# A change to a kernel

A Trainium2 kernel in Tile for eight cores. Each change is traced through the code before it is run; then its result is given, and at the end why.

## The reference

~~~python
import numpy as np
import jax
import jax.numpy as jnp
def _softmax(x, axis=-1):
    return jax.nn.softmax(x, axis=axis)
def _gelu(x):
    return jax.nn.gelu(x, approximate=True)
def _silu(x):
    return jax.nn.silu(x)
def _sigmoid(x):
    return jax.nn.sigmoid(x)
def _layernorm(x, axis=-1, eps=1e-05):
    m = jnp.mean(x, axis=axis, keepdims=True)
    v = jnp.var(x, axis=axis, keepdims=True)
    return (x - m) / jnp.sqrt(v + eps)
def _scatter_add(tgt, idx, src, axis=0):
    return tgt.at[idx].add(src)
def _segment_sum(src, seg, n):
    return jax.ops.segment_sum(src, seg, n)
kernel_name = 'mk_prb_d1_jaxref_r8_962966'
def setup_float32(seed: int=0):
    np.random.seed(seed)
    _w = jnp.asarray
    def _L0_attn_setup():
        import jax, jax.numpy as jnp
        import numpy as np
        import math
        D_MODEL, N_HEADS, D_K, D_C, D_HR = (128, 8, 128, 32, 32)
        B, S = (4, 256)
        key = jax.random.key(0)
        ks = jax.random.split(key, 17)
        def lin(k, fan_in, fan_out):
            lim = 1.0 / math.sqrt(fan_in)
            kw, kb = jax.random.split(k)
            W = jax.random.uniform(kw, (fan_in, fan_out), jnp.float32, -lim, lim)
            b = jax.random.uniform(kb, (fan_out,), jnp.float32, -lim, lim)
            return (W, b)
        W_DQ, b_DQ = lin(ks[0], D_MODEL, D_C)
        W_UQ, b_UQ = lin(ks[1], D_C, N_HEADS * D_K)
        W_DKV, b_DKV = lin(ks[2], D_MODEL, D_C)
        W_UK, b_UK = lin(ks[3], D_C, N_HEADS * D_K)
        W_UV, b_UV = lin(ks[4], D_C, N_HEADS * D_K)
        W_QR, b_QR = lin(ks[5], D_C, N_HEADS * D_HR)
        W_KR, b_KR = lin(ks[6], D_MODEL, D_HR)
        W_O, b_O = lin(ks[7], N_HEADS * D_K, D_MODEL)
        h_t = jax.random.normal(ks[8], (B, S, D_MODEL), jnp.float32)
        return {'h_t': h_t, 'W_DQ': W_DQ, 'b_DQ': b_DQ, 'W_UQ': W_UQ, 'b_UQ': b_UQ, 'W_DKV': W_DKV, 'b_DKV': b_DKV, 'W_UK': W_UK, 'b_UK': b_UK, 'W_UV': W_UV, 'b_UV': b_UV, 'W_QR': W_QR, 'b_QR': b_QR, 'W_KR': W_KR, 'b_KR': b_KR, 'W_O': W_O, 'b_O': b_O}
    _L0_attn_in = _L0_attn_setup()
    def _L0_ffn_setup():
        import jax, jax.numpy as jnp
        import numpy as np
        B, S, D, E, F, TOP_K = (4, 256, 128, 8, 512, 2)
        key = jax.random.key(0)
        k0, k1, k2, k3 = jax.random.split(key, 4)
        init = lambda k, shape, fan: (jax.random.normal(k, shape, jnp.float32) / np.sqrt(fan)).astype(jnp.float32)
        return {'x': jax.random.normal(k0, (B, S, D), jnp.float32), 'gate_w': init(k1, (D, E), D), 'w1': init(k2, (E, D, F), D), 'b1': jnp.zeros((E, F), jnp.float32), 'w2': init(k3, (E, F, D), F), 'b2': jnp.zeros((E, D), jnp.float32)}
    _L0_ffn_in = _L0_ffn_setup()
    _d = {'L0_attn_h_t': _L0_attn_in['h_t'], 'L0_attn_W_DQ': _L0_attn_in['W_DQ'], 'L0_attn_b_DQ': _L0_attn_in['b_DQ'], 'L0_attn_W_UQ': _L0_attn_in['W_UQ'], 'L0_attn_b_UQ': _L0_attn_in['b_UQ'], 'L0_attn_W_DKV': _L0_attn_in['W_DKV'], 'L0_attn_b_DKV': _L0_attn_in['b_DKV'], 'L0_attn_W_UK': _L0_attn_in['W_UK'], 'L0_attn_b_UK': _L0_attn_in['b_UK'], 'L0_attn_W_UV': _L0_attn_in['W_UV'], 'L0_attn_b_UV': _L0_attn_in['b_UV'], 'L0_attn_W_QR': _L0_attn_in['W_QR'], 'L0_attn_b_QR': _L0_attn_in['b_QR'], 'L0_attn_W_KR': _L0_attn_in['W_KR'], 'L0_attn_b_KR': _L0_attn_in['b_KR'], 'L0_attn_W_O': _L0_attn_in['W_O'], 'L0_attn_b_O': _L0_attn_in['b_O'], 'L0_ffn_gate_w': _L0_ffn_in['gate_w'], 'L0_ffn_w1': _L0_ffn_in['w1'], 'L0_ffn_b1': _L0_ffn_in['b1'], 'L0_ffn_w2': _L0_ffn_in['w2'], 'L0_ffn_b2': _L0_ffn_in['b2']}
    _x0 = _d['L0_attn_h_t']
    _d['L0_attn_h_t'] = jax.random.normal(jax.random.fold_in(jax.random.key(0), 1), (4, 1024, 128), dtype=_x0.dtype)
    del _x0
    return _d
def reference_float32(L0_attn_h_t, L0_attn_W_DQ, L0_attn_b_DQ, L0_attn_W_UQ, L0_attn_b_UQ, L0_attn_W_DKV, L0_attn_b_DKV, L0_attn_W_UK, L0_attn_b_UK, L0_attn_W_UV, L0_attn_b_UV, L0_attn_W_QR, L0_attn_b_QR, L0_attn_W_KR, L0_attn_b_KR, L0_attn_W_O, L0_attn_b_O, L0_ffn_gate_w, L0_ffn_w1, L0_ffn_b1, L0_ffn_w2, L0_ffn_b2):
    def _L0_attn_ref(h_t, W_DQ, b_DQ, W_UQ, b_UQ, W_DKV, b_DKV, W_UK, b_UK, W_UV, b_UV, W_QR, b_QR, W_KR, b_KR, W_O, b_O):
        import jax, jax.numpy as jnp
        import numpy as np
        import math
        D_MODEL, N_HEADS, D_K, D_C, D_HR = (128, 8, 128, 32, 32)
        B, S = (4, 256)
        b, s, _ = h_t.shape
        c_q = h_t @ W_DQ + b_DQ
        c_kv = h_t @ W_DKV + b_DKV
        q_c = (c_q @ W_UQ + b_UQ).reshape(b, s, N_HEADS, D_K).transpose(0, 2, 1, 3)
        k_c = (c_kv @ W_UK + b_UK).reshape(b, s, N_HEADS, D_K).transpose(0, 2, 1, 3)
        v_c = (c_kv @ W_UV + b_UV).reshape(b, s, N_HEADS, D_K).transpose(0, 2, 1, 3)
        q_r = (c_q @ W_QR + b_QR).reshape(b, s, N_HEADS, D_HR).transpose(0, 2, 1, 3)
        k_r = (h_t @ W_KR + b_KR)[:, None, :, :]
        k_r = jnp.broadcast_to(k_r, (b, N_HEADS, s, D_HR))
        q = jnp.concatenate([q_c, q_r], axis=-1)
        k = jnp.concatenate([k_c, k_r], axis=-1)
        scale = 1.0 / math.sqrt(D_K + D_HR)
        scores = jnp.einsum('bhsd,bhtd->bhst', q, k) * scale
        attn = jax.nn.softmax(scores, axis=-1)
        o = jnp.einsum('bhst,bhtd->bhsd', attn, v_c)
        o = o.transpose(0, 2, 1, 3).reshape(b, s, N_HEADS * D_K)
        return o @ W_O + b_O
    def _L0_ffn_ref(x, gate_w, w1, b1, w2, b2):
        import jax, jax.numpy as jnp
        import numpy as np
        B, S, D, E, F, TOP_K = (4, 256, 128, 8, 512, 2)
        b, s, d = x.shape
        e = gate_w.shape[1]
        xf = x.reshape(-1, d)
        t = xf.shape[0]
        logits = xf @ gate_w
        top_w, top_idx = jax.lax.top_k(logits, TOP_K)
        top_w = jax.nn.softmax(top_w.astype(jnp.float32), axis=-1).astype(x.dtype)
        combine = jnp.zeros((t, e), x.dtype).at[jnp.arange(t)[:, None], top_idx].add(top_w)
        h = jax.nn.gelu(jnp.einsum('td,edf->tef', xf, w1) + b1, approximate=False)
        y = jnp.einsum('tef,efd->ted', h, w2) + b2
        out = jnp.einsum('ted,te->td', y, combine)
        return out.reshape(b, s, d)
    x = L0_attn_h_t
    xn = _layernorm(x, axis=-1)
    x = x + _L0_attn_ref(xn, L0_attn_W_DQ, L0_attn_b_DQ, L0_attn_W_UQ, L0_attn_b_UQ, L0_attn_W_DKV, L0_attn_b_DKV, L0_attn_W_UK, L0_attn_b_UK, L0_attn_W_UV, L0_attn_b_UV, L0_attn_W_QR, L0_attn_b_QR, L0_attn_W_KR, L0_attn_b_KR, L0_attn_W_O, L0_attn_b_O) + _L0_ffn_ref(xn, L0_ffn_gate_w, L0_ffn_w1, L0_ffn_b1, L0_ffn_w2, L0_ffn_b2)
    return x
_drawn_inputs = setup_float32
def setup_float32(seed=0):
    import zlib
    import numpy as np
    out = dict(_drawn_inputs(seed))
    spreads = {'L0_ffn_b1': (0.0, 0.8), 'L0_ffn_b2': (0.0, 0.72)}
    factors = {'L0_attn_W_DQ': 8.0,
     'L0_attn_b_DQ': 8.0,
     'L0_attn_W_UQ': 8.0,
     'L0_attn_b_UQ': 8.0,
     'L0_attn_W_DKV': 8.0,
     'L0_attn_b_DKV': 4.722,
     'L0_attn_W_UK': 8.0,
     'L0_attn_b_UK': 64.0,
     'L0_attn_W_UV': 3.744,
     'L0_attn_W_QR': 8.0,
     'L0_attn_b_QR': 8.0,
     'L0_attn_W_KR': 8.0,
     'L0_attn_b_KR': 64.0,
     'L0_attn_b_O': 19.569,
     'L0_attn_b_UV': 6.191}
    for name, (base, spread) in spreads.items():
        noise = np.random.default_rng([zlib.crc32(name.encode()), seed]).standard_normal(out[name].shape)
        drawn = base * np.exp(spread * noise) if base else spread * noise
        out[name] = jnp.asarray(drawn.astype(out[name].dtype))
    for name, factor in factors.items():
        out[name] = (out[name] * factor).astype(out[name].dtype)
    return out
def setup_inputs():
    return {k: jnp.asarray(v).astype(jnp.bfloat16) for k, v in setup_float32(0).items()}
def reference(**inputs):
    out = reference_float32(**{k: v.astype(jnp.float32) for k, v in inputs.items()})
    return jax.tree.map(lambda v: v.astype(jnp.bfloat16), out)
~~~

## The kernel

This version passes the check below.

~~~python
import concourse.bass as bass
import concourse.tile as tile
from concourse import mybir
from concourse.masks import make_identity
F32 = mybir.dt.float32
BF = mybir.dt.bfloat16
FP16 = mybir.dt.float16
AF = mybir.ActivationFunctionType
ALU = mybir.AluOpType
AX = mybir.AxisListType
EN = mybir.EngineType
NH = 8
MSC = 64.0
BIG = 3.0e38
N1 = 12
S1_SLOTS = (3, 4, 5, 6, 7, 8, 9, 11, 13, 15)
def input_shard_spec():
    return {"L0_attn_h_t": (("core_a", "core_b"), None, None)}
def kernel(tc, ins, outs):
    nc = tc.nc
    with (
        tc.sbuf_pool(name="cst", bufs=1) as cst,
        tc.sbuf_pool(name="wrk", bufs=1) as wrk,
        tc.psum_pool(name="ps", bufs=1) as ps,
        tc.manual_schedule(engines={EN.PE, EN.Activation, EN.DVE, EN.Pool, EN.SP}),
    ):
        body(tc, nc, ins, outs[0], cst, wrk, ps)
def body(tc, nc, ins, out, cst, wrk, ps):
    x = ins["L0_attn_h_t"]
    W = {k[8:]: v for k, v in ins.items() if k.startswith("L0_attn_") and k != "L0_attn_h_t"}
    G = {k[7:]: v for k, v in ins.items() if k.startswith("L0_ffn_")}
    def row(v):
        return v[:].rearrange("(o n) -> o n", o=1)
    def big():
        return ps.tile([128, 2, 512], F32, name="big", tag="big", bufs=3)
    def rb(shape, dt=F32):
        return ps.tile(shape, dt, name="rb", tag="rb", bufs=2)
    nc.scalar.preload_act_table(AF.Gelu)
    xa = cst.tile([128, 8, 128], BF, name="xa")
    uqk = cst.tile([65, 1024], BF, name="uqk")
    wk = cst.tile([128, 64], BF, name="wk")
    wqr = cst.tile([33, 256], BF, name="wqr")
    wdq = cst.tile([128, 128], BF, name="wdq")
    cqbb = cst.tile([128, 1], BF, name="cqbb")
    gw = cst.tile([128, 8], BF, name="gw")
    w1 = cst.tile([128, 8, 512], BF, name="w1")
    w2 = cst.tile([128, 8, 4, 128], BF, name="w2")
    b1r = cst.tile([8, 512], BF, name="b1r")
    b2c = cst.tile([33, 128], FP16, name="b2c")
    b2r = cst.tile([8, 128], BF, name="b2r")
    uv = cst.tile([32, 1024], BF, name="uv")
    wo = cst.tile([128, 8, 128], BF, name="wo")
    buvr = cst.tile([8, 128], BF, name="buvr")
    bdkv = cst.tile([128, 1], BF, name="bdkv")
    bo = cst.tile([1, 128], BF, name="bo")
    idb = cst.tile([128, 128], BF, name="idb")
    idh = cst.tile([128, 128], FP16, name="idh")
    idm = cst.tile([128, 128], BF, name="idm")
    make_identity(nc, idb[:])
    nc.gpsimd.memset(cqbb[:], 0.0)
    nc.gpsimd.memset(wdq[:], 0.0)
    nc.scalar.dma_start(out=uqk[0:32, :], in_=W["W_UQ"][:, :])
    nc.scalar.dma_start(out=uqk[33:65, :], in_=W["W_UK"][:, :])
    pid = nc.sync.partition_id()
    half = pid % 2
    xf = x[0]
    nc.sync.dma_start(out=xa[:, 0:4, :], in_=xf[bass.ds(half * 512, 512), :].rearrange("(p t) d -> p t d", p=128))
    nc.sync.dma_start(out=xa[:, 4:8, :], in_=xf[bass.ds((1 - half) * 512, 512), :].rearrange("(p t) d -> p t d", p=128))
    nc.sync.dma_start(out=wk[:, 0:32], in_=W["W_DKV"][:, :])
    nc.sync.dma_start(out=wk[:, 32:64], in_=W["W_KR"][:, :])
    nc.gpsimd.dma_start(out=uqk[32:33, :], in_=row(W["b_UQ"]))
    nc.gpsimd.dma_start(out=wqr[0:32, :], in_=W["W_QR"][:, :])
    nc.gpsimd.dma_start(out=wqr[32:33, :], in_=row(W["b_QR"]))
    nc.gpsimd.dma_start(out=wdq[:, 0:32], in_=W["W_DQ"][:, :])
    for r in (0, 64):
        nc.gpsimd.dma_start(out=cqbb[r : r + 32, :], in_=W["b_DQ"][:].rearrange("(n o) -> n o", o=1))
    nc.gpsimd.dma_start(out=b1r[:], in_=G["b1"][:, :])
    nc.gpsimd.dma_start(out=gw[:], in_=G["gate_w"][:, :])
    for e in (slice(0, 2), slice(2, 5), slice(5, 8)):
        nc.sync.dma_start(out=w1[:, e, :], in_=G["w1"][e].rearrange("e d f -> d e f"))
        nc.sync.dma_start(out=w2[:, e, :, :], in_=G["w2"][e].rearrange("e (p c) d -> p e c d", p=128))
    nc.sync.dma_start(out=uv[:], in_=W["W_UV"][:, :])
    nc.sync.dma_start(out=wo[:], in_=W["W_O"][:, :].rearrange("(h p) d -> p h d", p=128))
    nc.sync.dma_start(out=buvr[:], in_=W["b_UV"][:].rearrange("(h p) -> h p", p=128))
    nc.sync.dma_start(out=b2r[:], in_=G["b2"][:, :])
    nc.sync.dma_start(out=bo[:], in_=row(W["b_O"]))
    for r in range(4):
        nc.sync.dma_start(out=bdkv[32 * r : 32 * r + 32, :], in_=W["b_DKV"][:].rearrange("(n o) -> n o", o=1))
    gts = cst.tile([64, 8, 64], FP16, name="gts")
    nc.vector.memset(gts[:], 0.0)
    combh = cst.tile([128, 4, 33], FP16, name="combh")
    nc.vector.memset(combh[:], 0.0)
    nc.vector.memset(combh[:, :, 32:33], 1.0)
    nc.vector.memset(b2c[:], 0.0)
    nc.vector.tensor_copy(idh[:], idb[:])
    nc.vector.tensor_scalar(idm[:], idb[:], -1.0 / MSC, None, op0=ALU.mult)
    kb = cst.tile([128, 1], F32, name="kb")
    nc.vector.tensor_tensor(kb[:], idb[:, 33:34], idb[:, 97:98], op=ALU.add)
    nc.vector.tensor_scalar(kb[:], kb[:], MSC, None, op0=ALU.mult)
    cqb = cst.tile([128, 1], F32, name="cqb")
    nc.vector.tensor_tensor(cqb[:], idb[:, 32:33], idb[:, 96:97], op=ALU.add)
    mt = cst.tile([128, 16, 128], BF, name="mt")
    nc.vector.memset(mt[:, 0:4, :].rearrange("p a b -> p (a b)"), 0.0)
    cv = cst.tile([128, 8, 33], BF, name="cv")
    def warm(n, w=128):
        wt = rb([128, 512])
        for _ in range(n):
            nc.tensor.matmul(wt[:, 0:w], lhsT=idb[:], rhs=idb[:, 0:w], start=True, stop=True, skip_group_check=True)
    warm(18)
    xn = cst.tile([128, 8, 128], FP16, name="xn")
    xnT = cst.tile([128, 1024], FP16, name="xnT")
    uqkT = cst.tile([128, 8, 66], BF, name="uqkT")
    pt = rb([128, 8, 66], BF)
    for h in range(NH):
        nc.tensor.transpose(pt[:, h, 0:65], uqk[0:65, h * 128 : (h + 1) * 128], idb[0:65, 0:65])
    nc.scalar.copy(uqkT[:, :, 0:65], pt[:, :, 0:65])
    wkT = cst.tile([64, 128], BF, name="wkT")
    pw = rb([64, 128], BF)
    nc.tensor.transpose(pw[:], wk[:], idb[:])
    nc.scalar.copy(wkT[:], pw[:])
    st6 = cst.tile([128, 8, 6], F32, name="st6")
    mv = cst.tile([128, 8, 2], F32, name="mv")
    rs = cst.tile([128, 8], F32, name="rs")
    nh = cst.tile([128, 4], F32, name="nh")
    nc.vector.memset(nh[:], -0.5)
    def stats(t):
        nc.vector.bn_stats(out=st6[:, t, :], in_=xa[:, t, :])
    def aggr(t):
        nc.vector.bn_aggr(out=mv[:, t, :], in_=st6[:, t, :])
    def rstd(g):
        q = slice(4 * g, 4 * g + 4)
        nc.gpsimd.tensor_scalar(rs[:, q], mv[:, q, 1], 1e-5, None, op0=ALU.add)
        nc.gpsimd.tensor_tensor(rs[:, q], rs[:, q], nh[:], op=ALU.pow)
    def norm(t, eng):
        eng.tensor_scalar(xn[:, t, :], xa[:, t, :], mv[:, t, 0:1], rs[:, t : t + 1], op0=ALU.subtract, op1=ALU.mult)
    V, P = nc.vector, nc.gpsimd
    for t in range(4):
        stats(t)
    for t in range(4):
        aggr(t)
    stats(4)
    rstd(0)
    stats(5)
    norm(0, V)
    norm(3, P)
    norm(1, V)
    norm(2, V)
    for t in (6, 7):
        stats(t)
    for t in range(4, 8):
        aggr(t)
    rstd(1)
    b1T = cst.tile([128, 4, 8], F32, name="b1T")
    gt = rb([64, 8, 34])
    for h in range(NH):
        nc.tensor.matmul(gt[0:32, h, 0:33], lhsT=uqkT[:, h, 33:65], rhs=uqkT[:, h, 0:33], start=True, stop=True, skip_group_check=True)
    for h in range(NH):
        nc.tensor.matmul(gt[32:64, h, 0:33], lhsT=wqr[0:33, 32 * h : 32 * h + 32], rhs=idb[0:33, 0:33], start=True, stop=True, skip_group_check=True)
    nc.scalar.copy(gts[:, :, 0:33], gt[:, :, 0:33])
    px = rb([128, 512], FP16)
    for t in range(4):
        nc.tensor.transpose(px[:, t * 128 : (t + 1) * 128], xn[:, t, :], idh[:])
    nc.vector.tensor_copy(xnT[:, 0:512], px[:])
    hp_ = rb([128, 512])
    nc.tensor.matmul(hp_[:], lhsT=wkT[:], rhs=gts[:].rearrange("p h c -> p (h c)"), start=True, stop=True)
    hk = cst.tile([128, 512], FP16, name="hk")
    nc.scalar.mul(hk[:], hp_[:], 1.0 / float(160.0) ** 0.5)
    norm(4, V)
    norm(6, P)
    norm(5, V)
    norm(7, P)
    pb = rb([128, 4, 8], BF)
    for c in range(4):
        nc.tensor.transpose(pb[:, c, :], b1r[:, c:512:4], idb[0:8, 0:8])
    nc.scalar.copy(b1T[:], pb[:])
    nc.gpsimd.tensor_copy(wdq[:, 64:96], wdq[:, 0:32])
    nc.gpsimd.tensor_tensor(cqb[:], cqb[:], cqbb[:], op=ALU.add)
    cq = cst.tile([128, 512], FP16, name="cq")
    kp = cst.tile([128, 4, 1024], FP16, name="kp")
    units = [(st, p) for st in range(4) for p in range(4)]
    pms, qms, pts, ss, us, fin, hts = {}, {}, {}, {}, {}, {}, {}
    def keys_mm(p):
        pk = big()
        for g in range(2):
            nc.tensor.matmul(pk[:, g, :], lhsT=hk[:, p * 128 : (p + 1) * 128], rhs=xnT[:, g * 512 : (g + 1) * 512], start=True, stop=True)
        return pk
    def keys(p):
        pk = keys_mm(p)
        nc.scalar.activation(kp[:, p, :].rearrange("p (g t) -> p g t", g=2), pk[:], AF.Identity, bias=kb[:, 0:1])
    def s1_step(k):
        st, p = units[k // 2]
        g, u = k % 2, k // 2
        s = big()
        for a in range(2):
            r = slice(64 * a, 64 * a + 64)
            nc.tensor.matmul(s[:, a, :], lhsT=cq[r, st * 128 : (st + 1) * 128], rhs=kp[r, p, g * 512 : (g + 1) * 512], start=True, stop=True)
        if k % 4 == 0:
            pms[u // 2] = wrk.tile([128, 2, 2, 2], F32, name="pm", tag="pm", bufs=4)
        pm = pms[u // 2]
        nc.vector.tensor_reduce(out=pm[:, u % 2, g, :], in_=s[:], axis=AX.X, op=ALU.max)
        if k % 4 == 3:
            nc.vector.tensor_tensor(mt[:, u - 1 : u + 1, 33:128:64], pm[:, :, 0, :], pm[:, :, 1, :], op=ALU.max)
    def caq(i):
        pq = rb([128, 2, 128])
        for b in range(2):
            nc.tensor.matmul(pq[:, b, :], lhsT=mt[:, 2 * i + b, :], rhs=idm[:], start=True, stop=True, skip_group_check=True)
        st = i // 2
        qm = wrk.tile([128, 2, 128], FP16, name="qm", tag="qm", bufs=4)
        nc.vector.tensor_tensor(qm[:], pq[:], cq[:, st * 128 : (st + 1) * 128].unsqueeze(1).to_broadcast([128, 2, 128]), op=ALU.add)
        qms[2 * i], qms[2 * i + 1] = qm[:, 0, :], qm[:, 1, :]
    def up(h):
        e = h // 2
        ph = big()
        for b in range(2):
            c = 2 * (h % 2) + b
            nc.tensor.matmul(ph[:, b, :], lhsT=w1[:, e, c:512:4], rhs=xnT[:, 0:512], start=True, stop=True)
        for b in range(2):
            c = 2 * (h % 2) + b
            ht = wrk.tile([128, 512], BF, name="ht", tag="ht", bufs=14)
            nc.scalar.activation(ht[:], ph[:, b, :], AF.Gelu, bias=b1T[:, c, e : e + 1])
            hts[e, c] = ht
    lg = cst.tile([128, 4, 8], F32, name="lg")
    top = cst.tile([128, 4, 8], F32, name="top")
    sel = cst.tile([128, 4, 8], F32, name="sel")
    mid = cst.tile([128, 4], F32, name="mid")
    comb = cst.tile([128, 4, 8], F32, name="comb")
    combT = cst.tile([33, 512], FP16, name="combT")
    acc = cst.tile([128, 4, 128], F32, name="acc")
    pys = {}
    def down(h):
        e = h // 2
        if h % 2 == 0:
            pys[e] = rb([128, 4, 128])
        py = pys[e]
        for t in (2 * (h % 2), 2 * (h % 2) + 1):
            for c in range(4):
                nc.tensor.matmul(py[:, t, :], lhsT=hts[e, c][:, t * 128 : (t + 1) * 128], rhs=w2[:, e, c, :], start=(c == 0), stop=(c == 3), skip_group_check=True)
    def down_comb(e):
        yw = wrk.tile([128, 4, 128], F32, name="yw", tag="yw", bufs=2)
        nc.vector.tensor_tensor(yw[:], pys[e][:], comb[:, :, e].unsqueeze(2).to_broadcast([128, 4, 128]), op=ALU.mult)
        nc.gpsimd.tensor_tensor(acc[:], acc[:], yw[:], op=ALU.add)
    def gate_mm():
        pg = rb([128, 4, 8])
        for t in range(4):
            nc.tensor.matmul(pg[:, t, :], lhsT=xnT[:, t * 128 : (t + 1) * 128], rhs=gw[:], start=True, stop=True, skip_group_check=True)
        nc.vector.tensor_copy(lg[:], pg[:])
    def router_a():
        for t in range(4):
            nc.vector.max(out=top[:, t, :], in_=lg[:, t, :])
        nc.vector.tensor_tensor(mid[:], top[:, :, 0], top[:, :, 1], op=ALU.add)
        nc.vector.memset(top[:, :, 2:8], BIG)
        nc.vector.tensor_scalar(mid[:], mid[:], 0.5, None, op0=ALU.mult)
        for t in range(4):
            nc.vector.match_replace(out=sel[:, t, :], in_to_replace=top[:, t, :], in_values=lg[:, t, :], imm_value=-BIG)
        nc.vector.tensor_tensor(comb[:], lg[:], mid[:].unsqueeze(2).to_broadcast([128, 4, 8]), op=ALU.subtract)
    def router_b():
        nc.scalar.activation(comb[:], comb[:], AF.Tanh)
        nc.gpsimd.tensor_scalar(sel[:], sel[:], -BIG, None, op0=ALU.is_equal)
        nc.gpsimd.tensor_scalar(comb[:], comb[:], 0.5, 0.5, op0=ALU.mult, op1=ALU.add)
        nc.gpsimd.tensor_tensor(comb[:], comb[:], sel[:], op=ALU.mult)
        nc.gpsimd.tensor_copy(combh[:, :, 0:8], comb[:])
    def router_T():
        pcT = rb([33, 512], FP16)
        for t in range(4):
            nc.tensor.transpose(pcT[:, t * 128 : (t + 1) * 128], combh[:, t, :], idh[:])
        nc.scalar.copy(combT[:], pcT[:])
    def values():
        pv = rb([128, 8, 32])
        for t in range(8):
            nc.tensor.matmul(pv[:, t, :], lhsT=xnT[:, t * 128 : (t + 1) * 128], rhs=wk[:, 0:32], start=True, stop=True, skip_group_check=True)
        nc.scalar.copy(cv[:, :, 0:32], pv[:])
    up(0)
    pq = rb([128, 512])
    nc.tensor.matmul(pq[:], lhsT=wdq[:], rhs=xnT[:, 0:512], start=True, stop=True)
    nc.vector.tensor_scalar(cq[:], pq[:], cqb[:, 0:1], None, op0=ALU.add)
    px = rb([128, 512], FP16)
    for t in range(4):
        nc.tensor.transpose(px[:, t * 128 : (t + 1) * 128], xn[:, 4 + t, :], idh[:])
    nc.vector.tensor_copy(xnT[:, 512:1024], px[:])
    pk = keys_mm(0)
    nc.vector.tensor_scalar(kp[:, 0, 0:512], pk[:, 0, :], kb[:, 0:1], None, op0=ALU.add)
    nc.scalar.activation(kp[:, 0, 512:1024], pk[:, 1, :], AF.Identity, bias=kb[:, 0:1])
    up(1)
    s1_step(0)
    nc.gpsimd.memset(cv[:], 1.0)
    nc.gpsimd.memset(mt[:, 4:16, :].rearrange("p a b -> p (a b)"), 0.0)
    nc.gpsimd.tensor_copy(acc[:], xa[:, 0:4, :])
    gate_mm()
    s1_step(1)
    router_a()
    k = 2
    extra = {2: [lambda: keys(1)], 3: [router_b], 4: [lambda: keys(2)], 6: [lambda: keys(3)], 10: [router_T], 12: [values]}
    for h in range(2, 20):
        if h < 16:
            up(h)
        if 0 <= h - 3 < 16:
            down(h - 3)
        for f in extra.get(h, []):
            f()
        if k < N1 and h in S1_SLOTS:
            s1_step(k)
            k += 1
        if h >= 4 and h % 2 == 0 and h <= 18:
            down_comb((h - 4) // 2)
    uvT = cst.tile([128, 8, 32], BF, name="uvT")
    buvT = cst.tile([128, 8], BF, name="buvT")
    wvo = cst.tile([128, 2, 128], FP16, name="wvo")
    def outw1():
        pu = rb([128, 9, 32], BF)
        for h in range(NH):
            nc.tensor.transpose(pu[:, h, :], uv[:, h * 128 : (h + 1) * 128], idb[0:32, 0:32])
        nc.tensor.transpose(pu[:, 8, 0:8], buvr[:], idb[0:8, 0:8])
        nc.vector.tensor_copy(uvT[:], pu[:, 0:8, :])
        nc.vector.tensor_copy(buvT[:], pu[:, 8, 0:8])
    def outw2():
        pvo = rb([128, 2, 128])
        for h in range(NH):
            q = 32 * (h % 4)
            nc.tensor.matmul(pvo[q : q + 32, h // 4, :], lhsT=uvT[:, h, :], rhs=wo[:, h, :], start=True, stop=True, tile_position=(0, q), skip_group_check=True)
        nc.vector.tensor_copy(wvo[:], pvo[:])
    def outw3():
        pc = rb([1, 128])
        for h in range(NH):
            nc.tensor.matmul(pc[:], lhsT=buvT[:, h : h + 1], rhs=wo[:, h, :], start=(h == 0), stop=False)
        for j in range(2):
            nc.tensor.matmul(pc[:], lhsT=bdkv[:], rhs=wvo[:, j, :], start=False, stop=False)
        nc.tensor.matmul(pc[:], lhsT=idb[0:1, 0:1], rhs=bo[:], start=False, stop=True)
        nc.vector.tensor_copy(b2c[0:8, :], b2r[:])
        nc.vector.tensor_copy(b2c[32:33, :], pc[:])
    def s2_fill(j):
        u, g = j // 2, j % 2
        p = units[u][1]
        s = big()
        for t in range(4):
            for a in range(2):
                r = slice(64 * a, 64 * a + 64)
                k0 = (4 * g + t) * 128
                nc.tensor.matmul(s[:, a, t * 128 : (t + 1) * 128], lhsT=kp[r, p, k0 : k0 + 128], rhs=qms[u][r, :], start=True, stop=True, skip_group_check=True)
        ss[j] = s
    def expo(j):
        u, g = j // 2, j % 2
        if g == 0:
            pts[u] = wrk.tile([128, 2, 1024], BF, name="pT", tag="pT", bufs=4)
        nc.scalar.activation(pts[u][:, :, 512 * g : 512 * g + 512], ss[j][:], AF.Exp)
    un = {st: cst.tile([128, 8, 32], FP16, name=f"un{st}") for st in range(4)}
    def pv(u):
        st, p = units[u]
        po = rb([128, 2, 33])
        for a in range(2):
            for t in range(8):
                nc.tensor.matmul(po[:, a, :], lhsT=pts[u][:, a, t * 128 : (t + 1) * 128], rhs=cv[:, t, :], start=(t == 0), stop=(t == 7), skip_group_check=True)
        ri = wrk.tile([128, 2], F32, name="ri", tag="ri", bufs=4)
        nc.vector.reciprocal(ri[:], po[:, :, 32])
        nc.vector.tensor_tensor(un[st][:, 2 * p : 2 * p + 2, :], po[:, :, 0:32], ri[:].unsqueeze(2).to_broadcast([128, 2, 32]), op=ALU.mult)
    ob = [cst.tile([128, 128], BF, name=f"ob{st}") for st in range(4)]
    every = [cst.tile([128, 8, 128], BF, name=f"ev{st}") for st in range(4)]
    of = out[:, :, :].rearrange("b s d -> (b s) d").rearrange("(r p t) d -> p r t d", r=8, p=128)
    def fin2(st):
        pT = rb([128, 2, 128], FP16)
        for j in range(2):
            nc.tensor.transpose(pT[:, j, :], un[st][:, 4 * j : 4 * j + 4, :].rearrange("p h c -> p (h c)"), idh[:])
        uT = wrk.tile([128, 2, 128], FP16, name="uT", tag="uT", bufs=2)
        nc.vector.tensor_copy(uT[:], pT[:])
        fin[st] = uT
    def fin3(st, cc):
        uT = fin[st]
        pf = rb([128, 128])
        for j in range(2):
            nc.tensor.matmul(pf[:], lhsT=uT[:, j, :], rhs=wvo[:, j, :], start=(j == 0), stop=False)
        nc.tensor.matmul(pf[:], lhsT=combT[:, st * 128 : (st + 1) * 128], rhs=b2c[:], start=False, stop=True)
        nc.vector.tensor_tensor(ob[st][:], pf[:], acc[:, st, :], op=ALU.add)
        cc.remote_dma_broadcast_einops(every[st][:], ob[st][:], remote_sem=cc.sems[st], repeat="R p d -> S p R d")
    def store(st, cc):
        cc.wait_inc(cc.sems[st], 16, acquire=[every[st][:]])
        nc.sync.dma_start(out=of[:, :, st, :], in_=every[st][:])
    with tc.collective(replica_groups=[list(range(8))], shared_outs=[e[:] for e in every], sems=4) as cc:
        caq(0)
        s2_fill(0)
        todo = {1: [outw1], 3: [outw2], 5: [outw3]}
        for st in range(3):
            todo.setdefault(8 * st + 11, []).append(lambda st=st: fin2(st))
            todo.setdefault(8 * st + 13, []).append(lambda st=st: fin3(st, cc))
        for j in range(32):
            u, g = j // 2, j % 2
            expo(j)
            if k < 32 and j % 4 != 3:
                s1_step(k)
                k += 1
            if j % 4 == 2 and j < 28:
                caq(j // 4 + 1)
            if j + 1 < 32:
                s2_fill(j + 1)
            if g == 1 and u >= 1:
                pv(u - 1)
            for f in todo.get(j, []):
                f()
        pv(15)
        fin2(3)
        for st in range(3):
            store(st, cc)
        fin3(3, cc)
        store(3, cc)
~~~

## The check

Each version is built for the chip and then run in the instruction-level simulator with its race detector on. The run must end, and the outputs must be finite and agree with the reference within bounds. A version can fail by a data race, a semaphore race, a deadlock, NaN or inf, wrong values, a read of memory that it has not written, or a refusal by the build. The simulator fills memory that was never written with NaN and refuses most reads of bytes that still belong to an earlier tile. Tile gives a tile its slot at its first write; tiles of one tag take their slots in the order in which the code first writes them, while other ready work may be reordered; a deadlock over slots is found when the kernel is built.

## Change 1, to the kernel above

~~~diff
--- before.py
+++ after.py
@@ -32,10 +32,10 @@
     def row(v):
         return v[:].rearrange("(o n) -> o n", o=1)
     def big():
-        return ps.tile([128, 2, 512], F32, name="big", tag="big", bufs=3)
-    def rb(shape, dt=F32):
-        return ps.tile(shape, dt, name="rb", tag="rb", bufs=2)
-    nc.scalar.preload_act_table(AF.Gelu)
+        return ps.tile([128, 2, 512], F32, name="big", tag="big", bufs=2)
+    def sp(dt=F32):
+        return ps.tile([128, 2, 512 if dt == F32 else 1024], dt, name="sp", tag="sp", bufs=2)
+    nc.scalar.preload_act_table(AF.Sqrt)
     xa = cst.tile([128, 8, 128], BF, name="xa")
     uqk = cst.tile([65, 1024], BF, name="uqk")
     wk = cst.tile([128, 64], BF, name="wk")
@@ -56,6 +56,8 @@
     idb = cst.tile([128, 128], BF, name="idb")
     idh = cst.tile([128, 128], FP16, name="idh")
     idm = cst.tile([128, 128], BF, name="idm")
+    nc.gpsimd.dma_start(out=wqr[0:32, :], in_=W["W_QR"][:, :])
+    nc.gpsimd.dma_start(out=uqk[32:33, :], in_=row(W["b_UQ"]))
     make_identity(nc, idb[:])
     nc.gpsimd.memset(cqbb[:], 0.0)
     nc.gpsimd.memset(wdq[:], 0.0)
@@ -68,13 +70,11 @@
     nc.sync.dma_start(out=xa[:, 4:8, :], in_=xf[bass.ds((1 - half) * 512, 512), :].rearrange("(p t) d -> p t d", p=128))
     nc.sync.dma_start(out=wk[:, 0:32], in_=W["W_DKV"][:, :])
     nc.sync.dma_start(out=wk[:, 32:64], in_=W["W_KR"][:, :])
-    nc.gpsimd.dma_start(out=uqk[32:33, :], in_=row(W["b_UQ"]))
-    nc.gpsimd.dma_start(out=wqr[0:32, :], in_=W["W_QR"][:, :])
     nc.gpsimd.dma_start(out=wqr[32:33, :], in_=row(W["b_QR"]))
+    nc.gpsimd.dma_start(out=b1r[:], in_=G["b1"][:, :])
     nc.gpsimd.dma_start(out=wdq[:, 0:32], in_=W["W_DQ"][:, :])
     for r in (0, 64):
         nc.gpsimd.dma_start(out=cqbb[r : r + 32, :], in_=W["b_DQ"][:].rearrange("(n o) -> n o", o=1))
-    nc.gpsimd.dma_start(out=b1r[:], in_=G["b1"][:, :])
     nc.gpsimd.dma_start(out=gw[:], in_=G["gate_w"][:, :])
     for e in (slice(0, 2), slice(2, 5), slice(5, 8)):
         nc.sync.dma_start(out=w1[:, e, :], in_=G["w1"][e].rearrange("e d f -> d e f"))
@@ -102,79 +102,87 @@
     mt = cst.tile([128, 16, 128], BF, name="mt")
     nc.vector.memset(mt[:, 0:4, :].rearrange("p a b -> p (a b)"), 0.0)
     cv = cst.tile([128, 8, 33], BF, name="cv")
-    def warm(n, w=128):
-        wt = rb([128, 512])
+    eps = cst.tile([128, 1], F32, name="eps")
+    nc.vector.memset(eps[:], 1e-5)
+    def warm(dst, n):
         for _ in range(n):
-            nc.tensor.matmul(wt[:, 0:w], lhsT=idb[:], rhs=idb[:, 0:w], start=True, stop=True, skip_group_check=True)
-    warm(18)
+            nc.tensor.matmul(dst, lhsT=idb[:], rhs=idb[:], start=True, stop=True, skip_group_check=True)
     xn = cst.tile([128, 8, 128], FP16, name="xn")
     xnT = cst.tile([128, 1024], FP16, name="xnT")
     uqkT = cst.tile([128, 8, 66], BF, name="uqkT")
-    pt = rb([128, 8, 66], BF)
-    for h in range(NH):
-        nc.tensor.transpose(pt[:, h, 0:65], uqk[0:65, h * 128 : (h + 1) * 128], idb[0:65, 0:65])
-    nc.scalar.copy(uqkT[:, :, 0:65], pt[:, :, 0:65])
     wkT = cst.tile([64, 128], BF, name="wkT")
-    pw = rb([64, 128], BF)
-    nc.tensor.transpose(pw[:], wk[:], idb[:])
-    nc.scalar.copy(wkT[:], pw[:])
+    hk = cst.tile([128, 512], FP16, name="hk")
+    b1T = cst.tile([128, 4, 8], F32, name="b1T")
     st6 = cst.tile([128, 8, 6], F32, name="st6")
     mv = cst.tile([128, 8, 2], F32, name="mv")
     rs = cst.tile([128, 8], F32, name="rs")
-    nh = cst.tile([128, 4], F32, name="nh")
-    nc.vector.memset(nh[:], -0.5)
+    nb = cst.tile([128, 8], F32, name="nb")
     def stats(t):
         nc.vector.bn_stats(out=st6[:, t, :], in_=xa[:, t, :])
     def aggr(t):
         nc.vector.bn_aggr(out=mv[:, t, :], in_=st6[:, t, :])
+    def std(g):
+        q = slice(4 * g, 4 * g + 4)
+        nc.scalar.activation(rs[:, q], mv[:, q, 1], AF.Sqrt, bias=eps[:, 0:1])
     def rstd(g):
         q = slice(4 * g, 4 * g + 4)
-        nc.gpsimd.tensor_scalar(rs[:, q], mv[:, q, 1], 1e-5, None, op0=ALU.add)
-        nc.gpsimd.tensor_tensor(rs[:, q], rs[:, q], nh[:], op=ALU.pow)
-    def norm(t, eng):
-        eng.tensor_scalar(xn[:, t, :], xa[:, t, :], mv[:, t, 0:1], rs[:, t : t + 1], op0=ALU.subtract, op1=ALU.mult)
-    V, P = nc.vector, nc.gpsimd
+        nc.vector.reciprocal(rs[:, q], rs[:, q])
+    def norm(t):
+        nc.vector.tensor_scalar(xn[:, t, :], xa[:, t, :], mv[:, t, 0:1], rs[:, t : t + 1], op0=ALU.subtract, op1=ALU.mult)
+    wm = sp()
+    warm(wm[:, 0, 0:128], 12)
+    pt = sp(BF)
+    for h in range(NH):
+        nc.tensor.transpose(pt[:, 0, 66 * h : 66 * h + 65], uqk[0:65, h * 128 : (h + 1) * 128], idb[0:65, 0:65])
+    warm(wm[:, 0, 0:128], 6)
+    ptv = pt[:, 0, 0:528].rearrange("p (h c) -> p h c", h=8)
+    nc.scalar.copy(uqkT[:, :, 0:65], ptv[:, :, 0:65])
     for t in range(4):
         stats(t)
     for t in range(4):
         aggr(t)
-    stats(4)
+    std(0)
+    gt = big()
+    gtv = gt[0:64, 0, 0:272].rearrange("p (h c) -> p h c", h=8)
+    for h in range(NH):
+        nc.tensor.matmul(gtv[0:32, h, 0:33], lhsT=uqkT[:, h, 33:65], rhs=uqkT[:, h, 0:33], start=True, stop=True, skip_group_check=True)
+    for h in range(NH):
+        nc.tensor.matmul(gtv[32:64, h, 0:33], lhsT=wqr[0:33, 32 * h : 32 * h + 32], rhs=idb[0:33, 0:33], start=True, stop=True, skip_group_check=True)
+    nc.tensor.transpose(pt[0:64, 1, 0:128], wk[:], idb[:])
+    nc.scalar.copy(gts[:, :, 0:33], gtv[:, :, 0:33])
+    nc.scalar.copy(wkT[:], pt[0:64, 1, 0:128])
+    for t in (4, 5):
+        stats(t)
     rstd(0)
-    stats(5)
-    norm(0, V)
-    norm(3, P)
-    norm(1, V)
-    norm(2, V)
-    for t in (6, 7):
-        stats(t)
+    stats(6)
+    for t in range(4):
+        norm(t)
+    stats(7)
     for t in range(4, 8):
         aggr(t)
+    px = sp(FP16)
+    for t in range(2):
+        nc.tensor.transpose(px[:, 0, t * 128 : (t + 1) * 128], xn[:, t, :], idh[:])
+    nc.tensor.matmul(gt[:, 1, :], lhsT=wkT[:], rhs=gts[:].rearrange("p h c -> p (h c)"), start=True, stop=True)
+    for t in range(2, 4):
+        nc.tensor.transpose(px[:, 0, t * 128 : (t + 1) * 128], xn[:, t, :], idh[:])
+    for c in range(4):
+        nc.tensor.transpose(pt[:, 1, 256 + 8 * c : 264 + 8 * c], b1r[:, c:512:4], idb[0:8, 0:8])
+    nc.vector.tensor_copy(xnT[:, 0:512], px[:, 0, 0:512])
+    std(1)
+    nc.scalar.preload_act_table(AF.Gelu)
+    nc.scalar.copy(b1T[:].rearrange("p c e -> p (c e)"), pt[:, 1, 256:288])
+    nc.scalar.mul(hk[:], gt[:, 1, :], 1.0 / float(160.0) ** 0.5)
     rstd(1)
-    b1T = cst.tile([128, 4, 8], F32, name="b1T")
-    gt = rb([64, 8, 34])
-    for h in range(NH):
-        nc.tensor.matmul(gt[0:32, h, 0:33], lhsT=uqkT[:, h, 33:65], rhs=uqkT[:, h, 0:33], start=True, stop=True, skip_group_check=True)
-    for h in range(NH):
-        nc.tensor.matmul(gt[32:64, h, 0:33], lhsT=wqr[0:33, 32 * h : 32 * h + 32], rhs=idb[0:33, 0:33], start=True, stop=True, skip_group_check=True)
-    nc.scalar.copy(gts[:, :, 0:33], gt[:, :, 0:33])
-    px = rb([128, 512], FP16)
-    for t in range(4):
-        nc.tensor.transpose(px[:, t * 128 : (t + 1) * 128], xn[:, t, :], idh[:])
-    nc.vector.tensor_copy(xnT[:, 0:512], px[:])
-    hp_ = rb([128, 512])
-    nc.tensor.matmul(hp_[:], lhsT=wkT[:], rhs=gts[:].rearrange("p h c -> p (h c)"), start=True, stop=True)
-    hk = cst.tile([128, 512], FP16, name="hk")
-    nc.scalar.mul(hk[:], hp_[:], 1.0 / float(160.0) ** 0.5)
-    norm(4, V)
-    norm(6, P)
-    norm(5, V)
-    norm(7, P)
-    pb = rb([128, 4, 8], BF)
-    for c in range(4):
-        nc.tensor.transpose(pb[:, c, :], b1r[:, c:512:4], idb[0:8, 0:8])
-    nc.scalar.copy(b1T[:], pb[:])
+    norm(4)
+    norm(5)
     nc.gpsimd.tensor_copy(wdq[:, 64:96], wdq[:, 0:32])
     nc.gpsimd.tensor_tensor(cqb[:], cqb[:], cqbb[:], op=ALU.add)
+    q = slice(6, 8)
+    nc.gpsimd.tensor_tensor(nb[:, q], mv[:, q, 0], rs[:, q], op=ALU.mult)
+    nc.gpsimd.tensor_scalar(nb[:, q], nb[:, q], -1.0, None, op0=ALU.mult)
+    for t in (6, 7):
+        nc.gpsimd.tensor_scalar(xn[:, t, :], xa[:, t, :], rs[:, t : t + 1], nb[:, t : t + 1], op0=ALU.mult, op1=ALU.add)
     cq = cst.tile([128, 512], FP16, name="cq")
     kp = cst.tile([128, 4, 1024], FP16, name="kp")
     units = [(st, p) for st in range(4) for p in range(4)]
@@ -190,7 +198,7 @@
     def s1_step(k):
         st, p = units[k // 2]
         g, u = k % 2, k // 2
-        s = big()
+        s = sp()
         for a in range(2):
             r = slice(64 * a, 64 * a + 64)
             nc.tensor.matmul(s[:, a, :], lhsT=cq[r, st * 128 : (st + 1) * 128], rhs=kp[r, p, g * 512 : (g + 1) * 512], start=True, stop=True)
@@ -200,13 +208,13 @@
         nc.vector.tensor_reduce(out=pm[:, u % 2, g, :], in_=s[:], axis=AX.X, op=ALU.max)
         if k % 4 == 3:
             nc.vector.tensor_tensor(mt[:, u - 1 : u + 1, 33:128:64], pm[:, :, 0, :], pm[:, :, 1, :], op=ALU.max)
-    def caq(i):
-        pq = rb([128, 2, 128])
+    def caq(i, m):
+        pq = m[:, 1, 0:256].rearrange("p (b s) -> p b s", b=2)
         for b in range(2):
             nc.tensor.matmul(pq[:, b, :], lhsT=mt[:, 2 * i + b, :], rhs=idm[:], start=True, stop=True, skip_group_check=True)
         st = i // 2
         qm = wrk.tile([128, 2, 128], FP16, name="qm", tag="qm", bufs=4)
-        nc.vector.tensor_tensor(qm[:], pq[:], cq[:, st * 128 : (st + 1) * 128].unsqueeze(1).to_broadcast([128, 2, 128]), op=ALU.add)
+        nc.vector.tensor_tensor(qm[:], pq, cq[:, st * 128 : (st + 1) * 128].unsqueeze(1).to_broadcast([128, 2, 128]), op=ALU.add)
         qms[2 * i], qms[2 * i + 1] = qm[:, 0, :], qm[:, 1, :]
     def up(h):
         e = h // 2
@@ -228,22 +236,19 @@
     acc = cst.tile([128, 4, 128], F32, name="acc")
     pys = {}
     def down(h):
-        e = h // 2
-        if h % 2 == 0:
-            pys[e] = rb([128, 4, 128])
-        py = pys[e]
-        for t in (2 * (h % 2), 2 * (h % 2) + 1):
+        e, q = h // 2, 2 * (h % 2)
+        py = sp()
+        for t in (0, 1):
             for c in range(4):
-                nc.tensor.matmul(py[:, t, :], lhsT=hts[e, c][:, t * 128 : (t + 1) * 128], rhs=w2[:, e, c, :], start=(c == 0), stop=(c == 3), skip_group_check=True)
-    def down_comb(e):
-        yw = wrk.tile([128, 4, 128], F32, name="yw", tag="yw", bufs=2)
-        nc.vector.tensor_tensor(yw[:], pys[e][:], comb[:, :, e].unsqueeze(2).to_broadcast([128, 4, 128]), op=ALU.mult)
-        nc.gpsimd.tensor_tensor(acc[:], acc[:], yw[:], op=ALU.add)
+                nc.tensor.matmul(py[:, 0, 128 * t : 128 * t + 128], lhsT=hts[e, c][:, (q + t) * 128 : (q + t + 1) * 128], rhs=w2[:, e, c, :], start=(c == 0), stop=(c == 3), skip_group_check=True)
+        yw = wrk.tile([128, 2, 128], F32, name="yw", tag="yw", bufs=3)
+        nc.vector.tensor_tensor(yw[:], py[:, 0, 0:256].rearrange("p (t d) -> p t d", t=2), comb[:, q : q + 2, e].unsqueeze(2).to_broadcast([128, 2, 128]), op=ALU.mult)
+        nc.gpsimd.tensor_tensor(acc[:, q : q + 2, :], acc[:, q : q + 2, :], yw[:], op=ALU.add)
     def gate_mm():
-        pg = rb([128, 4, 8])
+        pg = sp()[:, 0, 0:32].rearrange("p (t e) -> p t e", t=4)
         for t in range(4):
             nc.tensor.matmul(pg[:, t, :], lhsT=xnT[:, t * 128 : (t + 1) * 128], rhs=gw[:], start=True, stop=True, skip_group_check=True)
-        nc.vector.tensor_copy(lg[:], pg[:])
+        nc.vector.tensor_copy(lg[:], pg)
     def router_a():
         for t in range(4):
             nc.vector.max(out=top[:, t, :], in_=lg[:, t, :])
@@ -260,26 +265,38 @@
         nc.gpsimd.tensor_tensor(comb[:], comb[:], sel[:], op=ALU.mult)
         nc.gpsimd.tensor_copy(combh[:, :, 0:8], comb[:])
     def router_T():
-        pcT = rb([33, 512], FP16)
+        pcT = sp(FP16)[0:33, 0, 0:512]
         for t in range(4):
             nc.tensor.transpose(pcT[:, t * 128 : (t + 1) * 128], combh[:, t, :], idh[:])
-        nc.scalar.copy(combT[:], pcT[:])
+        nc.scalar.copy(combT[:], pcT)
     def values():
-        pv = rb([128, 8, 32])
+        pv = sp()[:, 0, 0:256].rearrange("p (t c) -> p t c", t=8)
         for t in range(8):
             nc.tensor.matmul(pv[:, t, :], lhsT=xnT[:, t * 128 : (t + 1) * 128], rhs=wk[:, 0:32], start=True, stop=True, skip_group_check=True)
-        nc.scalar.copy(cv[:, :, 0:32], pv[:])
-    up(0)
-    pq = rb([128, 512])
-    nc.tensor.matmul(pq[:], lhsT=wdq[:], rhs=xnT[:, 0:512], start=True, stop=True)
-    nc.vector.tensor_scalar(cq[:], pq[:], cqb[:, 0:1], None, op0=ALU.add)
-    px = rb([128, 512], FP16)
+        nc.scalar.copy(cv[:, :, 0:32], pv)
+    u0 = big()
+    q0 = sp()
+    def gelu(ph, b, h):
+        e, c = h // 2, 2 * (h % 2) + b
+        ht = wrk.tile([128, 512], BF, name="ht", tag="ht", bufs=14)
+        nc.scalar.activation(ht[:], ph[:, b, :], AF.Gelu, bias=b1T[:, c, e : e + 1])
+        hts[e, c] = ht
+    nc.tensor.matmul(u0[:, 0, :], lhsT=w1[:, 0, 0:512:4], rhs=xnT[:, 0:512], start=True, stop=True)
+    gelu(u0, 0, 0)
+    nc.tensor.matmul(q0[:, 0, :], lhsT=wdq[:], rhs=xnT[:, 0:512], start=True, stop=True)
+    nc.tensor.matmul(q0[:, 1, :], lhsT=hk[:, 0:128], rhs=xnT[:, 0:512], start=True, stop=True)
+    nc.vector.tensor_scalar(cq[:, 0:128], q0[:, 0, 0:128], cqb[:, 0:1], None, op0=ALU.add)
+    nc.vector.tensor_scalar(kp[:, 0, 0:512], q0[:, 1, :], kb[:, 0:1], None, op0=ALU.add)
+    nc.tensor.matmul(u0[:, 1, :], lhsT=w1[:, 0, 1:512:4], rhs=xnT[:, 0:512], start=True, stop=True)
+    gelu(u0, 1, 0)
+    px = sp(FP16)
     for t in range(4):
-        nc.tensor.transpose(px[:, t * 128 : (t + 1) * 128], xn[:, 4 + t, :], idh[:])
-    nc.vector.tensor_copy(xnT[:, 512:1024], px[:])
-    pk = keys_mm(0)
-    nc.vector.tensor_scalar(kp[:, 0, 0:512], pk[:, 0, :], kb[:, 0:1], None, op0=ALU.add)
-    nc.scalar.activation(kp[:, 0, 512:1024], pk[:, 1, :], AF.Identity, bias=kb[:, 0:1])
+        nc.tensor.transpose(px[:, 0, t * 128 : (t + 1) * 128], xn[:, 4 + t, :], idh[:])
+    nc.vector.tensor_copy(xnT[:, 512:1024], px[:, 0, 0:512])
+    nc.vector.tensor_scalar(cq[:, 128:512], q0[:, 0, 128:512], cqb[:, 0:1], None, op0=ALU.add)
+    k0 = big()
+    nc.tensor.matmul(k0[:, 0, :], lhsT=hk[:, 0:128], rhs=xnT[:, 512:1024], start=True, stop=True)
+    nc.scalar.activation(kp[:, 0, 512:1024], k0[:, 0, :], AF.Identity, bias=kb[:, 0:1])
     up(1)
     s1_step(0)
     nc.gpsimd.memset(cv[:], 1.0)
@@ -287,46 +304,45 @@
     nc.gpsimd.tensor_copy(acc[:], xa[:, 0:4, :])
     gate_mm()
     s1_step(1)
+    keys(1)
     router_a()
     k = 2
-    extra = {2: [lambda: keys(1)], 3: [router_b], 4: [lambda: keys(2)], 6: [lambda: keys(3)], 10: [router_T], 12: [values]}
-    for h in range(2, 20):
+    extra = {3: [router_b, lambda: keys(2)], 5: [lambda: keys(3)], 10: [router_T], 12: [values]}
+    for h in range(2, 19):
         if h < 16:
             up(h)
-        if 0 <= h - 3 < 16:
+        if h >= 3:
             down(h - 3)
         for f in extra.get(h, []):
             f()
         if k < N1 and h in S1_SLOTS:
             s1_step(k)
             k += 1
-        if h >= 4 and h % 2 == 0 and h <= 18:
-            down_comb((h - 4) // 2)
     uvT = cst.tile([128, 8, 32], BF, name="uvT")
     buvT = cst.tile([128, 8], BF, name="buvT")
     wvo = cst.tile([128, 2, 128], FP16, name="wvo")
     def outw1():
-        pu = rb([128, 9, 32], BF)
+        pu = sp(BF)[:, 0, 0:288].rearrange("p (h c) -> p h c", h=9)
         for h in range(NH):
             nc.tensor.transpose(pu[:, h, :], uv[:, h * 128 : (h + 1) * 128], idb[0:32, 0:32])
         nc.tensor.transpose(pu[:, 8, 0:8], buvr[:], idb[0:8, 0:8])
         nc.vector.tensor_copy(uvT[:], pu[:, 0:8, :])
         nc.vector.tensor_copy(buvT[:], pu[:, 8, 0:8])
     def outw2():
-        pvo = rb([128, 2, 128])
+        pvo = sp()[:, 0, 0:256].rearrange("p (j d) -> p j d", j=2)
         for h in range(NH):
             q = 32 * (h % 4)
             nc.tensor.matmul(pvo[q : q + 32, h // 4, :], lhsT=uvT[:, h, :], rhs=wo[:, h, :], start=True, stop=True, tile_position=(0, q), skip_group_check=True)
-        nc.vector.tensor_copy(wvo[:], pvo[:])
+        nc.vector.tensor_copy(wvo[:], pvo)
     def outw3():
-        pc = rb([1, 128])
+        pc = sp()[0:1, 0, 0:128]
         for h in range(NH):
-            nc.tensor.matmul(pc[:], lhsT=buvT[:, h : h + 1], rhs=wo[:, h, :], start=(h == 0), stop=False)
+            nc.tensor.matmul(pc, lhsT=buvT[:, h : h + 1], rhs=wo[:, h, :], start=(h == 0), stop=False)
         for j in range(2):
-            nc.tensor.matmul(pc[:], lhsT=bdkv[:], rhs=wvo[:, j, :], start=False, stop=False)
-        nc.tensor.matmul(pc[:], lhsT=idb[0:1, 0:1], rhs=bo[:], start=False, stop=True)
+            nc.tensor.matmul(pc, lhsT=bdkv[:], rhs=wvo[:, j, :], start=False, stop=False)
+        nc.tensor.matmul(pc, lhsT=idb[0:1, 0:1], rhs=bo[:], start=False, stop=True)
         nc.vector.tensor_copy(b2c[0:8, :], b2r[:])
-        nc.vector.tensor_copy(b2c[32:33, :], pc[:])
+        nc.vector.tensor_copy(b2c[32:33, :], pc)
     def s2_fill(j):
         u, g = j // 2, j % 2
         p = units[u][1]
@@ -343,9 +359,9 @@
             pts[u] = wrk.tile([128, 2, 1024], BF, name="pT", tag="pT", bufs=4)
         nc.scalar.activation(pts[u][:, :, 512 * g : 512 * g + 512], ss[j][:], AF.Exp)
     un = {st: cst.tile([128, 8, 32], FP16, name=f"un{st}") for st in range(4)}
-    def pv(u):
+    def pv(u, m):
         st, p = units[u]
-        po = rb([128, 2, 33])
+        po = m[:, 0, 0:66].rearrange("p (a c) -> p a c", a=2)
         for a in range(2):
             for t in range(8):
                 nc.tensor.matmul(po[:, a, :], lhsT=pts[u][:, a, t * 128 : (t + 1) * 128], rhs=cv[:, t, :], start=(t == 0), stop=(t == 7), skip_group_check=True)
@@ -356,25 +372,25 @@
     every = [cst.tile([128, 8, 128], BF, name=f"ev{st}") for st in range(4)]
     of = out[:, :, :].rearrange("b s d -> (b s) d").rearrange("(r p t) d -> p r t d", r=8, p=128)
     def fin2(st):
-        pT = rb([128, 2, 128], FP16)
+        pT = sp(FP16)[:, 0, 0:256].rearrange("p (j s) -> p j s", j=2)
         for j in range(2):
             nc.tensor.transpose(pT[:, j, :], un[st][:, 4 * j : 4 * j + 4, :].rearrange("p h c -> p (h c)"), idh[:])
         uT = wrk.tile([128, 2, 128], FP16, name="uT", tag="uT", bufs=2)
-        nc.vector.tensor_copy(uT[:], pT[:])
+        nc.vector.tensor_copy(uT[:], pT)
         fin[st] = uT
     def fin3(st, cc):
         uT = fin[st]
-        pf = rb([128, 128])
+        pf = sp()[:, 0, 0:128]
         for j in range(2):
-            nc.tensor.matmul(pf[:], lhsT=uT[:, j, :], rhs=wvo[:, j, :], start=(j == 0), stop=False)
-        nc.tensor.matmul(pf[:], lhsT=combT[:, st * 128 : (st + 1) * 128], rhs=b2c[:], start=False, stop=True)
-        nc.vector.tensor_tensor(ob[st][:], pf[:], acc[:, st, :], op=ALU.add)
+            nc.tensor.matmul(pf, lhsT=uT[:, j, :], rhs=wvo[:, j, :], start=(j == 0), stop=False)
+        nc.tensor.matmul(pf, lhsT=combT[:, st * 128 : (st + 1) * 128], rhs=b2c[:], start=False, stop=True)
+        nc.vector.tensor_tensor(ob[st][:], pf, acc[:, st, :], op=ALU.add)
         cc.remote_dma_broadcast_einops(every[st][:], ob[st][:], remote_sem=cc.sems[st], repeat="R p d -> S p R d")
     def store(st, cc):
         cc.wait_inc(cc.sems[st], 16, acquire=[every[st][:]])
         nc.sync.dma_start(out=of[:, :, st, :], in_=every[st][:])
     with tc.collective(replica_groups=[list(range(8))], shared_outs=[e[:] for e in every], sems=4) as cc:
-        caq(0)
+        caq(0, sp())
         s2_fill(0)
         todo = {1: [outw1], 3: [outw2], 5: [outw3]}
         for st in range(3):
@@ -383,18 +399,20 @@
         for j in range(32):
             u, g = j // 2, j % 2
             expo(j)
+            if j + 1 < 32:
+                s2_fill(j + 1)
             if k < 32 and j % 4 != 3:
                 s1_step(k)
                 k += 1
-            if j % 4 == 2 and j < 28:
-                caq(j // 4 + 1)
-            if j + 1 < 32:
-                s2_fill(j + 1)
-            if g == 1 and u >= 1:
-                pv(u - 1)
+            if g == 0:
+                m = sp() if u >= 1 else None
+                if u >= 1:
+                    pv(u - 1, m)
+                if u % 2 == 1 and u < 15:
+                    caq((u + 1) // 2, m)
             for f in todo.get(j, []):
                 f()
-        pv(15)
+        pv(15, sp())
         fin2(3)
         for st in range(3):
             store(st, cc)
~~~

### Trace

1. Hunks in order.
 - PSUM tags: `big` goes from 3 to 2 buffers, and `rb` becomes `sp` with 2 buffers of two banks. The preload becomes Sqrt.
 - Two Pool-queue loads move ahead of `make_identity`; the `b1r` load moves earlier.
 - Prologue: rstd becomes ScalarE Sqrt plus VectorE reciprocal. `pt` and `gt` are each shared by bank, and GpSimd normalises tiles 6 and 7 through `nb`.
 - `s1_step` takes `sp`; `caq(i, m)` uses bank 1 of a passed tile.
 - `down` is split into half tiles (`py[:, 0, ...]`), with the multiply by `comb` and the add into `acc` now inside it; `down_comb` goes.
 - `gate_mm`, `router_T`, `values` and `outw1..3` take views of `sp`.
 - The start of the main part is unrolled (`u0`, `q0`, `k0`, split `cq`). `extra` becomes `{3: [router_b, keys(2)], 5: [keys(3)], 10, 12}`, and the loop runs to 18.
 - `pv(u, m)` uses bank 0 of `m`; `fin2` and `fin3` take `sp`. The last loop puts `s2_fill` before `s1_step`, and `pv`/`caq` run at `g == 0`.

2. PSUM space. A `big` tile is 2*512*4 = 4096 bytes, two banks; two of them take four banks. An `sp` tile is 4096 bytes for F32, and 2*1024*2 = 4096 for BF or FP16; two take four banks. The total is 8 banks of 2 KiB, exactly the 16 KiB per partition. It fits.

3. Does the prologue block on `sp`? First writes go `wm`, `pt`, `px`, `q0`, second `px`. `wm` has only PE accesses, all before `px`, so `px` gets its slot. `pt` stays live until `nc.scalar.copy(b1T..., pt[:, 1, 256:288])`, after the four `b1r` transposes, none of which needs another slot. `q0` takes whichever slot frees first, `px` by the `xnT` copy or `pt` by the `b1T` copy. The second `px` needs the other. Neither release depends on `q0`. Closed.

4. Can the engine orders form a cycle? ScalarE runs `uqkT`, `std(0)`, `gts`, `wkT`, `std(1)`, `b1T`, `hk`. `std(1)` waits for the aggregates of tiles 4 to 7 on VectorE, which follow `norm(0..3)`. Those need `std(0)` only. The VectorE copy of `px` needs PE to pass the `gt[:, 1, :]` matmul, which needs `gts` and `wkT`, both ahead of `std(1)`. `rstd(1)` follows `std(1)`. No cycle.

5. Bank sharing in the prologue. `pt` columns 0..527 in bf16 are 1056 bytes, in bank 0; `wk` and `b1r` go to bank 1. Is bank 1 read by ScalarE for `wkT` while PE writes the `b1r` transposes? The matmul with `lhsT=wkT[:]` stands ahead of those transposes on PE and waits for that copy; PE executes matmuls in program order, as the Trainium skill's TensorE page states. `gtv` is bank 0 of `gt` and the product bank 1. Closed.

6. Operands and written bytes. `eps` is memset before `std`. `nb[:, 6:8]` is written by GpSimd before its use, from SBUF only, so no GpSimd operand is in PSUM. With bias `-mean*rs`, `xa*rs + nb` equals the normalisation. `b1T` viewed as "p (c e)" matches columns `256 + 8*c + e`. All read columns of `gtv` and `ptv` (0..32 and 0..64) are written.

7. `big` with two buffers. `gt`, `u0`, `k0`, then `up(1)`: `k0` needs `gt` released by `hk`, which is earlier on ScalarE; `up(1)` needs the two Gelu reads of `u0`. In the last loop `s2_fill(j+1)` needs `expo(j-1)`, written earlier. Closed.

8. Loop `h`, by hand. `ht` has 14 slots; after `up(2e+4)` the live count is 2*(2e+5) - 4e = 10. Fine. `h = 2`: `up(2)`, no `down`, nothing in `extra`. `h = 3`: `up(3)`, then `down(0)`, then `router_b`, `keys(2)`.
 `down(0)` now contains
 `nc.vector.tensor_tensor(yw[:], ..., comb[:, q : q + 2, e]..., op=ALU.mult)`
 with e = 0, q = 0. Who wrote `comb` by then? Before the loop, `router_a` ends with
 `nc.vector.tensor_tensor(comb[:], lg[:], mid[:]..., op=ALU.subtract)`.
 The remaining stages are all in `router_b`: the Tanh, `0.5*x + 0.5`, and the multiply by the `sel` mask. `router_b` is called after `down(0)`, because `if h >= 3: down(h - 3)` precedes `for f in extra.get(h, [])`.

9. Does anything reorder them? Dependencies follow the written order: the read in `down(0)` comes after the `router_a` write and before the Tanh that overwrites `comb`, so the Tanh waits for the read. No race and no unwritten byte: the read deterministically gets `lg - mid`. In the earlier code `down(0)` at `h = 3` did matmuls only, and `down_comb(0)` came at `h = 4`, after `router_b`.

10. Size of the error. For expert 0 and token tiles 0 and 1, half of the tokens, the weight should be 0 when the expert is unselected, else a value between 0 and 1. The weight used is logit minus the mean of the top two. Logits have spread near 1 and `mid` is typically above 1, so most unselected tokens get about -1 or below times the expert 0 output. That goes straight into `acc` and is never corrected. `down(1)` at `h = 4` and later halves see the finished `comb`. The values stay finite.

11. The rest, briefly. `caq(i)` at `j = 4i - 2` needs steps up to 4i+3: at `j = 2` steps to 14 are issued against 7; at `j = 22`, 29 against 27; at `j = 26` all 32 are issued, the twentieth at `j = 25`. `s2_fill(4)` at `j = 3` finds `qms[2]`. `pv(u-1)` at `j = 2u` follows `expo(2u-1)`. `pv` and `caq` share `m` in separate banks. `fin2(st)` at `8*st + 11` follows `pv(4st+3)` at `8*st + 8`. The semaphore lines of the collective are unchanged.

12. Forecast. Builds, orders and slots close; the one fault is certain on every schedule: expert 0 is combined for tiles 0 and 1 with unfinished router weights. The result is finite and wrong over half of the tokens, with an error of the order of the output's own feed-forward term, so the comparison with the reference should fail.

Verdict before the run: it gives wrong values (chance of passing: 3 in 100).

### Result

The version gave wrong values.

~~~text
AssertionError: relative error 1.559587e-01 > 2e-2
assert 0.15595873015646133 < 0.02
~~~

## Trying a fix

Steps 8 to 10 found this fault: `down(0)` at `h = 3` weights expert 0 with the unfinished `comb`, which accounts for the relative error 0.156 against 2e-2. `router_b` has to precede the first `down`; `h = 2` has none and already follows `router_a`.

~~~diff
--- before.py
+++ after.py
@@ -308,5 +308,5 @@
     router_a()
     k = 2
-    extra = {3: [router_b, lambda: keys(2)], 5: [lambda: keys(3)], 10: [router_T], 12: [values]}
+    extra = {2: [router_b], 3: [lambda: keys(2)], 5: [lambda: keys(3)], 10: [router_T], 12: [values]}
     for h in range(2, 19):
         if h < 16:
~~~

At `h = 2` the Tanh and the GpSimd stages are written after `router_a` and before `down(0)`, so all 16 halves read finished weights. The Tanh waits for VectorE work that needs only earlier ScalarE copies, so no cycle arises; `router_b` takes no PSUM slot. `keys(2)` still precedes step 4. The remaining risk is a second value fault hidden by the first; the recount of `kp`, `qms` and `hts` finds none. Chance of passing: 93 in 100.

The patched version passed the check.

The run confirms that finishing the router at `h = 2` cures the fault; the patched version was not run on a chip. On ScalarE the Tanh now stands ahead of the Gelus of `up(3)`. Running `extra` before `down` should also serve, since `router_b` would then precede `down(0)` at `h = 3` (not run). "needs only earlier ScalarE copies" is false: `s1_step(1)`, ahead of `router_a`, needs the Identity activation into `kp`, PE matmuls and GpSimd's `cqb`, all written earlier.

## Why change 1 failed

The deciding rule is Tile's: the written order fixes which value a read gets, and the dependency makes a later in-place write wait for that read. Order alone therefore cannot supply a stage that is called too late. A chip would compute the same wrong values, because the program itself asks for them (not run). Before the change the multiply stood in `down_comb`, first called at `h = 4`, after `router_b`.

The trace in hindsight. Steps 8 and 9 decided it: they place the read and show that nothing reorders it.

Step 8's count of 10 live `ht` tiles holds. At `h = 2e+4`, `up` has written 2*(2e+5) = 4e + 10 tiles and the last `down` was `down(2e)`, so expert e is still needed and 4e tiles are free.

Step 11's counts hold too: at `j = 2`, `j = 22` and `j = 25` the issued steps are as stated.

Step 10's logit spread remains an estimate, since the message measures the output and not the logits. The patched version keeps the slots, bank sharing and PSUM tags of steps 2 to 7, so those doubts are settled for the check.

To carry over. When a consumer is merged into an earlier call, as `down_comb` into `down`, find its new first trip and check that every stage whose result it needs, here the stages of `router_b` that rewrite `comb`, is called before it.
